# A change to a kernel

A Trainium2 kernel in raw Bass. Each change is traced through the code before it is run; then its result is given, and at the end why.

## The inputs

From the reference program:

~~~python
kernel_name = 'mk_seq_postln_d2_jaxref_r8_b38f14'
~~~

The reference program's inputs, by name, type and shape:

~~~text
L0_attn_x: float32 [1, 2048, 128]
L0_attn_w_qkv: float32 [3072, 128]
L0_attn_w_out: float32 [128, 1024]
L0_ffn_W1: float32 [128, 512]
L0_ffn_b1: float32 [512]
L0_ffn_W2: float32 [512, 128]
L0_ffn_b2: float32 [128]
L1_attn_dn_g: float32 [128]
L1_attn_dn_b: float32 [128]
L1_attn_gates_w: float32 [128, 384]
L1_attn_gates_b: float32 [384]
L1_attn_lr_w: float32 [128, 1]
L1_attn_lr_b: float32 [1]
L1_attn_out_w: float32 [128, 128]
L1_attn_out_b: float32 [128]
L1_attn_mn_g: float32 [128]
L1_attn_mn_b: float32 [128]
L1_attn_w1: float32 [128, 128]
L1_attn_b1: float32 [128]
L1_attn_w2: float32 [128, 128]
L1_attn_b2: float32 [128]
L1_ffn_routing_token: float32 [128]
L1_ffn_gamma_l: float32 [128]
L1_ffn_w1_l: float32 [64, 128]
L1_ffn_b1_l: float32 [64]
L1_ffn_w2_l: float32 [128, 64]
L1_ffn_b2_l: float32 [128]
L1_ffn_gamma_h: float32 [128]
L1_ffn_w1_h: float32 [512, 128]
L1_ffn_b1_h: float32 [512]
L1_ffn_w2_h: float32 [128, 512]
L1_ffn_b2_h: float32 [128]
~~~

## The kernel

This version passes the check below. Parts that the changes do not touch are left out, as marked.

~~~python
from contextlib import ExitStack
import numpy as np
import concourse.bass as bass
from concourse import mybir
F32 = mybir.dt.float32
F32R = mybir.dt.float32r
BF16 = mybir.dt.bfloat16
I32 = mybir.dt.int32
ALU = mybir.AluOpType
ACT = mybir.ActivationFunctionType
AX_X = mybir.AxisListType.X
P = 128
# ... lines 13 to 15 left out
def wait(eng, sem, value):
    if static(value) and value <= 0:
        return
    eng.wait_ge(sem, value)
def rope_tables(tokens, dim):
    half = dim // 2
    inv = (1.0 / 10000.0 ** (np.arange(0, dim, 2, dtype=np.float32) / np.float32(dim))).astype(np.float32)
    angle = np.outer(np.arange(tokens, dtype=np.float32), inv).astype(np.float32)
    cos, sin = np.cos(angle).T, np.sin(angle).T
    return (np.concatenate([cos] * 4).astype(np.float32),
            np.concatenate([sin, -sin, sin, -sin]).astype(np.float32))
def window_masks(blocked):
    q, j = np.arange(P)[:, None] % WINDOW, np.arange(2 * WINDOW)[None, :]
    seen = (j >= q) & (j <= q + WINDOW)
# ... lines 30 to 42 stand in the diff
    D = 64
    H = INNER // D
    NB = T // P
    G = 2
    GH = H // G
# ... lines 48 to 51 left out
    BLOCKED = -1e9
    NCH = INNER // P
    UNITS = NB * G
# ... lines 55 to 61 stand in the diff
    NF = late["b_f1"][1] - late["b_f1"][0]
    NHF = late["b_h1"][1] - late["b_h1"][0]
    LF = late["w_l1"][1] - late["w_l1"][0]
    KVW = 2 * C + 1
    WARMING = 18
# ... lines 67 to 75 stand in the diff
    DIGITS = 3
    ROUNDS = DESCENT // 2
    REBASE = (7, 14, 21, 28, 35, 42)
    LEAD = 6
    CAP = 80.0
    PIECES = [("in", 0), ("in", 1), ("out", 0), ("in", 2), ("out", 1), ("in", 3), ("out", 2), ("out", 3)]
    PIECES_EACH = 10
    BEFORE_DESCENT = 12
# ... lines 84 to 90 stand in the diff
        start = lambda i: BEFORE_DESCENT + (total - BEHIND_DESCENT - BEFORE_DESCENT) * (i - FIRST_CARRYING) // carrying
        return range(start(i), start(i + 1)) if i >= FIRST_CARRYING else range(0)
    BEHIND = range(PIECES_EACH * len(PIECES) - BEHIND_DESCENT, PIECES_EACH * len(PIECES))
    cos_np, sin_np = rope_tables(T, D)
    cos_dram = nc.inline_tensor(cos_np, name="rope_cos").ap()
    sin_dram = nc.inline_tensor(sin_np, name="rope_sin").ap()
# ... lines 97 to 103 stand in the diff
    with ExitStack() as ctx:
        scope = [ctx]
        def sb(name, shape, dt=F32):
            return scope[0].enter_context(nc.sbuf_tensor(name, shape, dt))
        def bank(name):
            return ctx.enter_context(nc.psum_tensor(name, [P, 512], F32))
        def sem(name):
            return ctx.enter_context(nc.semaphore(name))
        ident = sb("ident", [P, P])
# ... lines 113 to 115 left out
        late_tile = sb("late_tile", [P, late["end"][0]])
        W = {n: late_tile[:, a:b] for n, (a, b) in late.items() if n != "end"}
# ... lines 118 to 124 stand in the diff
        var_eps = sb("var_eps", [P, NB])
        rstd = sb("rstd", [P, NB])
# ... lines 127 to 171 left out
        ones_bf = sb("ones_bf", [P, P], BF16)
        second = ExitStack()
        scope[0] = second
# ... lines 175 to 188 stand in the diff
        g_matrix = sb("g_matrix", [P, C])
        zT = sb("zT", [P, C + 1])
# ... lines 191 to 193 left out
        weighted_keys = keys_T
# ... lines 195 to 224 left out
        tied = sb("tied", [P, NB])
        factor = sb("factor", [P, NB])
# ... lines 227 to 238 stand in the diff
        PT = bank("PT")
        VY = bank("VY")
        O_banks = ctx.enter_context(nc.psum_tensor("O", [P, 2, 512], F32))
        O_ps = O_banks[:, :, 0:PAIRS * DV].rearrange("p b (n d) -> p b n d", n=PAIRS)
        B = [S_banks[:, 0], S_banks[:, 1], QK[0][:], QK[1][:], PT[:], VY[:], O_banks[:, 0], O_banks[:, 1]]
        ld_x = [sem(f"ld_x{q}") for q in range(TG)]
        ld_ident, ld_masks, ld_wv, ld_wo = (sem("ld_" + n) for n in ("ident", "masks", "wv", "wo"))
# ... lines 246 to 282 left out
        ld_late = sem("ld_late")
# ... lines 284 to 289 left out
        channels_ps = sem("channels_ps")
        channels_kept = sem("channels_kept")
# ... lines 292 to 295 left out
        kv_ps = sem("kv_ps")
        kv_done = sem("kv_done")
# ... lines 298 to 314 stand in the diff
        transitions_ps = sem("transitions_ps")
        transitions_kept = sem("transitions_kept")
# ... lines 317 to 362 left out
        places_ps = sem("places_ps")
        score_done = sem("score_done")
# ... lines 365 to 374 stand in the diff
        delta_bias_added = sem("delta_bias_added")
        mn_tokens_ready = sem("mn_tokens_ready")
# ... lines 377 to 385 left out
        def _(sp):
            grp = lambda q: slice(GB * q, GB * q + GB)
            def load_x(q):
                sp.dma_start(x_sb[:, GB * q:GB * q + GB, :],
                             x[512 * q:512 * q + 512, :].rearrange("(n p) c -> p n c", p=P)).then_inc(ld_x[q], 16)
            def swap_halves(u, sides=(0, 2)):
                sp.wait_ge(rope_products_done, 2 * u + sides[1])
                c = slice(PAIRS * sides[0], PAIRS * sides[1])
                for r in range(0, P, D // 2):
                    other = r ^ (D // 2)
                    sp.dma_start(t_swap[other:other + D // 2, u % G, c], t_sin[r:r + D // 2, u % G, c]).then_inc(swapped[u % G], 16)
            def move_v(b):
                sp.wait_ge(qk_zeroed, 3)
                sp.wait_ge(v_kept, G * b + G)
                wait(sp, o_ps, G * b - G)
                to, own, last = v_before[:, b % 2], v_own[:, b % V_SLOTS], v_own[:, (b - 1) % V_SLOTS]
                sp.dma_start(to[32:64], own[0:32]).then_inc(v_moved[b % 2], 16)
                sp.dma_start(to[96:128], own[64:96]).then_inc(v_moved[b % 2], 16)
                sp.dma_start(to[64:96, 0], own[32:64, 0]).then_inc(v_moved[b % 2], 16)
                sp.dma_start(to[0:32, 1], own[96:128, 1]).then_inc(v_moved[b % 2], 16)
                if b > 0:
                    sp.dma_start(to[64:96, 1], last[32:64, 1]).then_inc(v_moved[b % 2], 16)
                    sp.dma_start(to[0:32, 0], last[96:128, 0]).then_inc(v_moved[b % 2], 16)
            def load_rope(h, cols):
                sp.dma_start(cos[:, cols], cos_dram[:, cols]).then_inc(ld_rope[h], 16)
                sp.dma_start(sin[:, cols], sin_dram[:, cols]).then_inc(ld_rope[h], 16)
            load_x(0)
            sp.dma_start(ident[:], ident_dram).then_inc(ld_ident, 16)
            load_rope(0, slice(0, P))
            sp.dma_start(wv[:], w_v).then_inc(ld_wv, 16)
            load_rope(1, slice(P, 4 * P))
            sp.dma_start(masks[:], mask_dram).then_inc(ld_masks, 16)
# ... lines 418 to 420 left out
            sp.dma_start(wo[:], w_o.rearrange("(n p) c -> p n c", p=P)).then_inc(ld_wo, 16)
            swap_halves(1)
            swap_halves(2)
            for u in range(UNITS):
# ... lines 425 to 428 left out
                for q in range(1, TG):
                    if u == UG * q - 7:
                        load_rope(2, slice(512 * q, 512 * q + 512))
                    if q > 1 and u == UG * q - 12:
                        load_x(q)
                if u % 2 == 1 and u // 2 in range(4, 4 + LATE_PIECES):
                    w = late["end"][0] // LATE_PIECES
                    c = slice(w * (u // 2 - 4), late["end"][0] if u // 2 == 3 + LATE_PIECES else w * (u // 2 - 3))
                    sp.dma_start(late_tile[:, c], late_weights[:, c]).then_inc(ld_late, 16)
                if u == 24:
                    sp.dma_start(rows[:].rearrange("p a c -> p (a c)"), row_vectors.unsqueeze(0).broadcast_to([P, 6 * C])).then_inc(ld_late, 16)
# ... lines 440 to 464 stand in the diff
                sp.wait_ge(share_done, q + 1)
                sp.dma_start(out_v[:, GB * q:GB * q + GB], XA[:, GB * q:GB * q + GB]).then_inc(stored, 16)
            sp.wait_ge(stored, 16 * TG)
        @block.tensor
        def _(pe):
            half = lambda u: u % G
            block_of = lambda u: slice(u // G * P, u // G * P + P)
            def project_qk(u):
                for j, w in enumerate((wq, wk)):
                    wait(pe, rope_products_done, 2 * (u - 1) + j + 1)
                    for m in range(PAIRS):
                        f = slice((PAIRS * half(u) + m) * P, (PAIRS * half(u) + m + 1) * P)
                        last = nc.tensor.matmul(QK[j][:, m * P:(m + 1) * P], w[:, f], xnT[:, block_of(u)], start=True, stop=True)
                    last.then_inc(qk_ps, 1)
            def project_v(u):
                b = u // G
                pe.wait_ge(xv_split, u // UG + 1)
                wait(pe, r1_done, u - 4)
                wait(pe, v_kept, u)
                for e in range(2):
                    tok = slice(D * e, D * e + P)
                    f = slice((half(u) * 2 + e) * GH * D // 2, (half(u) * 2 + e + 1) * GH * D // 2)
                    to = VY[:, e * GH * D // 2:(e + 1) * GH * D // 2]
# ... lines 488 to 491 left out
            def scores(u):
                pe.wait_ge(rope_done, 2 * u + 2)
                wait(pe, max_done, 2 * u)
# ... lines 495 to 502 left out
            def transpose_probs(u):
                pe.wait_ge(exp_done, 2 * u + 2)
                wait(pe, oT_done, u - 1)
# ... lines 506 to 509 left out
            def attend(u):
# ... lines 511 to 513 left out
                wait(pe, o_kept, u)
# ... lines 515 to 530 left out
            def project_out(u):
# ... lines 532 to 535 left out
                wait(pe, r1_done, u)
# ... lines 537 to 576 left out
            tok = lambda n: slice(n * P, (n + 1) * P)
            grp = lambda q: slice(q * 512, (q + 1) * 512)
            def to_channels(stage, q, src, arrived, count):
                t = stage * TG + q
                pe.wait_ge(arrived, count)
                wait(pe, channels_kept, t - 1)
# ... lines 583 to 585 left out
            pe.wait_ge(ld_late, LATE_LOADS)
            def hidden1(q):
                pe.wait_ge(channels_kept, q + 1)
                for j in range(NF):
                    n = NF * q + j
                    wait(pe, hidden_kept, n - 3)
                    nc.tensor.matmul(B[2 + j], W["w_f1"][:, tok(j)], xT[:, grp(q)], start=True,
                                     stop=True).then_inc(hidden_ps, 1)
            def out1(q):
                pe.wait_ge(hidden_kept, NF * (q + 1))
                wait(pe, ffn_added, q - 1)
                for i in range(GB):
                    for j in range(NF):
                        last = nc.tensor.matmul(B[6 + q % 2][:, tok(i)], hid[:, j, tok(GB * q + i)],
                                                W["w_f2"][:, tok(j)], start=(j == 0), stop=(j == NF - 1))
# ... lines 601 to 610 left out
            def keys_and_values(q):
                pe.wait_ge(channels_kept, TG + q + 1)
                for n in range(GB * q, GB * q + GB):
                    wait(pe, kv_done, n - 3)
                    nc.tensor.matmul(B[2 + n % 4][:, 0:KVW], xT[:, tok(n)], W["w_kv"], start=True,
                                     stop=True).then_inc(kv_ps, 1)
            def key_products(q):
                pe.wait_ge(channels_kept, 2 * TG + q + 1)
                wait(pe, gram_done, q - 1)
                for i in range(GB):
# ... lines 621 to 626 stand in the diff
                if s >= 1:
                    keys_and_values(s - 1)
            for s in range(TG + 1):
# ... lines 630 to 671 stand in the diff
                                            start=True, stop=True)
                last.then_inc(corrections_ps, 1)
            for m in range(NB // 2):
                pe.wait_ge(corrections_kept, m + 1)
                pe.wait_ge(weighted_keys_done, m // 2 + 1)
                wait(pe, transitions_kept, m - 1)
                for i in range(2):
                    n = 2 * m + i
                    nc.tensor.matmul(B[2 + m % 2][:, 256 * i:256 * i + C], corrections[:, n, 0:C], kv[:, n, 0:C],
                                     start=True, stop=True)
                    last = nc.tensor.matmul(B[2 + m % 2][:, 256 * i + C:256 * i + 256], corrections[:, n, 0:C], weighted_keys[:, n, :],
                                            start=True, stop=True)
                last.then_inc(transitions_ps, 1)
            for n in range(NB):
                last = nc.tensor.matmul(B[7][:, 0:C], weighted_keys[:, n, :], corrections[:, n, C:], start=(n == 0), stop=False,
                                        skip_group_check=True)
                if n < NB - 1:
                    wait(pe, state_kept, n - 1)
                    last = nc.tensor.matmul(B[5 + n % 2][:, 0:C], kv[:, n, 0:C], corrections[:, n, C:], start=True, stop=(n == 0),
# ... lines 691 to 716 left out
            for s in range(TG + 2):
                if s < TG:
                    to_channels(3, s, lambda n: XB[:, n, :], mn_tokens_ready, s + 1)
                if 1 <= s <= TG:
                    q = s - 1
                    pe.wait_ge(channels_kept, 3 * TG + q + 1)
                    wait(pe, mlp_hidden_kept, q - 1)
                    nc.tensor.matmul(B[2 + q % 2], W["w_m1"], xT[:, grp(q)], start=True, stop=True).then_inc(mlp_hidden_ps, 1)
                if s >= 2:
# ... lines 726 to 728 left out
                    wait(pe, mlp_added, q - 1)
# ... lines 730 to 733 left out
            def ffn_piece(p):
                side, q = PIECES[p // PIECES_EACH]
                part = p % PIECES_EACH
                half = part % 2
                if side == "in" and part < 2:
                    if half == 0:
                        pe.wait_ge(gains_folded, 2)
                        pe.wait_ge(channels_kept, 4 * TG + q + 1)
                        wait(pe, light_hidden_kept, q)
# ... lines 743 to 747 left out
                elif side == "in":
                    j = part // 2 - 1
                    n = NHF * q + j
                    if half == 0:
                        wait(pe, heavy_hidden_kept, n - 1)
# ... lines 753 to 828 left out
        def _(dve):
            count = [0]
            def chained(ins):
                count[0] += 1
                ins.then_inc(dve_step, 1)
                dve.wait_ge(dve_step, count[0])
            def rope_products(u):
                tok = slice(u // G * P, u // G * P + P)
# ... lines 837 to 875 left out
            def norm_request(src, q, meanwhile=lambda: None):
# ... lines 877 to 886 left out
                nc.vector.tensor_scalar(var_eps[:, GB * q:GB * q + GB], mean_var[:, GB * q:GB * q + GB, 1], EPS, None,
                                        ALU.add).then_inc(roots_wanted, 1)
# ... lines 889 to 895 left out
            def normalise_x(q):
                dve.wait_ge(rms_done, q + 1)
                dve.wait_ge(ld_x[q], 16)
                for n in range(GB * q, GB * q + GB):
                    nc.vector.tensor_scalar(xn[:, n, :], x_sb[:, n, :], rms[:, n:n + 1], None, ALU.mult).then_inc(x_normalised, 1)
            nc.vector.memset(v_own[:].rearrange("p s e n d -> p (s e n) d")[:, :, D:DV], 1.0).then_inc(v_ones, 1)
            grp = lambda q: slice(GB * q, GB * q + GB)
            bank4 = lambda b: B[b].rearrange("p (n c) -> p n c", n=GB)
# ... lines 904 to 941 left out
            for q in range(TG):
                dve.wait_ge(ffn_ps, q + 1)
                dve.wait_ge(x1_biased, q + 1)
                nc.vector.tensor_tensor(XC[:, grp(q)], bank4(6 + q % 2), XB[:, grp(q)], ALU.add).then_inc(ffn_added, 1)
# ... lines 946 to 950 left out
            def normalised_keys(q):
                dve.wait_ge(roots_done, roots[0] - TG + q + 1)
                nc.vector.tensor_tensor(kv[:, grp(q), 0:C], kv[:, grp(q), 0:C],
                                        rstd[:, grp(q)].unsqueeze(2).broadcast_to([P, GB, C]), ALU.mult).then_inc(keys_normalised, 1)
            roots[0] += TG
            for q in range(TG):
                for n in range(GB * q, GB * q + GB):
                    dve.wait_ge(kv_ps, n + 1)
                    nc.vector.tensor_tensor(kv[:, n, 0:KVW], B[2 + n % 4][:, 0:KVW], kv_bias_rows[:], ALU.add).then_inc(kv_done, 1)
                if q >= 2:
# ... lines 961 to 1001 stand in the diff
                    last = nc.vector.tensor_copy(state[:, 1, :], B[5][:, 0:C])
                else:
                    dve.wait_ge(state_kept, n)
                    last = nc.vector.tensor_tensor(state[:, n + 1, :], state[:, n, :], B[5 + n % 2][:, 0:C], ALU.add)
# ... lines 1006 to 1009 left out
            nc.vector.tensor_tensor(delta_bias[:], B[4][:, 0:C], row["b_do"], ALU.add).then_inc(delta_bias_kept, 1)
            for q in range(TG):
                dve.wait_ge(delta_ps, q + 1)
                dve.wait_ge(delta_bias_added, q + 1)
                nc.vector.tensor_tensor(XD[:, grp(q)], bank4(DELTA_BANKS[q]), XC[:, grp(q)], ALU.add).then_inc(delta_added, 1)
# ... lines 1015 to 1025 left out
            for q in range(TG):
                dve.wait_ge(mlp_ps, q + 1)
                dve.wait_ge(mlp_base_done, q + 1)
                nc.vector.tensor_tensor(XE[:, grp(q)], bank4(6 + q % 2), XC[:, grp(q)], ALU.add).then_inc(mlp_added, 1)
# ... lines 1030 to 1037 left out
            nc.vector.tensor_reduce(ends[:, 0:1], token_scores[:], AX_X, ALU.max).then_inc(ends_reduced, 1)
            nc.vector.tensor_reduce(ends[:, 1:2], token_scores[:], AX_X, ALU.max, apply_absolute_value=True).then_inc(ends_reduced, 1)
            def take_ffn(p):
                side, q = PIECES[p // PIECES_EACH]
                if side == "out" and p % PIECES_EACH == 1:
                    dve.wait_ge(light_ps, q + 1)
                    dve.wait_ge(light_base_done, q + 1)
                    nc.vector.tensor_tensor(XC[:, grp(q)], bank4(0), XC[:, grp(q)], ALU.add).then_inc(light_added, 1)
                if side == "out" and p % PIECES_EACH == PIECES_EACH - 1:
                    dve.wait_ge(heavy_ps, q + 1)
                    nc.vector.tensor_tensor(XE[:, grp(q)], bank4(2), spread(row["b_h2"]), ALU.add).then_inc(heavy_kept, 1)
            dve.wait_ge(endsT_ps, 1)
            chained(nc.vector.tensor_reduce(ends_max[:], B[6][0:2, 0:P], AX_X, ALU.max))
            nc.vector.tensor_scalar(ends_diagonal[:], ident[0:2, 0:2], ends_max[:], None, ALU.mult).then_inc(ends_diagonal_done, 1)
            dve.wait_ge(ends_ps, 1)
            nc.vector.tensor_scalar(base[:], B[6][:, 0:1], float(np.log(T / EFFECTIVE)), None, ALU.min).then_inc(small_done, 1)
            nc.vector.tensor_copy(digit[:], B[6][:, 1:2]).then_inc(small_done, 1)
            dve.wait_ge(small_done, 2)
            nc.vector.tensor_scalar(args[:], token_scores[:], base[:], CAP, ALU.subtract, ALU.min).then_inc(arguments_ready, 1)
# ... lines 1057 to 1151 left out
        def _(act):
# ... lines 1153 to 1179 left out
            def keep_xnT(q):
                act.wait_ge(xT_ps, q + 1)
                nc.scalar.copy(xnT[:, 512 * q:512 * q + 512], PT[:]).then_inc(xT_kept, 1)
# ... lines 1183 to 1224 left out
            grp = lambda q: slice(q * 512, (q + 1) * 512)
            bank4 = lambda b: B[b].rearrange("p (n c) -> p n c", n=GB)
            def from_transposes(stage, q, dst, scale=None, bias=None):
                t = stage * TG + q
                act.wait_ge(channels_ps, t + 1)
                if scale is None:
                    nc.scalar.copy(dst[:, grp(q)], B[t % 2]).then_inc(channels_kept, 1)
                else:
                    nc.scalar.activation(dst[:, grp(q)], B[t % 2], ACT.Identity, bias=bias, scale=scale).then_inc(channels_kept, 1)
            act.wait_ge(ld_late, LATE_LOADS)
# ... lines 1235 to 1250 left out
            def key_squares(q):
                for n in range(GB * q, GB * q + GB):
                    act.wait_ge(kv_done, n + 1)
                    last = nc.scalar.activation(XD[:, n, :], kv[:, n, 0:C], ACT.Square, accum_out=var_eps[:, n:n + 1])
# ... lines 1255 to 1262 left out
            khT_flat = keys_T[:].rearrange("p n c -> p (n c)")
            for s in range(TG + 1):
                if s < TG:
                    from_transposes(2, s, khT_flat)
# ... lines 1267 to 1279 stand in the diff
            for m in range(NB // 2):
                act.wait_ge(transitions_ps, m + 1)
                nc.scalar.mul(transitions[:, 2 * m:2 * m + 2], B[2 + m % 2].rearrange("p (n c) -> p n c", n=2), -1.0).then_inc(transitions_kept, 1)
            act.wait_ge(z_ps, 1)
            nc.scalar.copy(zT[:], B[2][:, 0:C + 1]).then_inc(z_kept, 1)
            act.wait_ge(z_kept, 1)
            nc.scalar.copy(z_bias[:], zT[:, C:C + 1].broadcast_to([P, C])).then_inc(z_kept, 1)
            act.wait_ge(e_ps, 1)
            nc.scalar.copy(e_matrix[:], B[3][:, 0:C]).then_inc(e_kept, 1)
            for s in range(TG + 1):
                if s < TG:
                    from_transposes(3, s, xT, W["mn_g"], W["mn_b"])
                if s >= 1:
                    act.wait_ge(mlp_hidden_ps, s)
                    nc.scalar.activation(hid[:, 0, grp(s - 1)], B[2 + (s - 1) % 2], ACT.Relu,
                                         bias=W["m_b1"]).then_inc(mlp_hidden_kept, 1)
            def activate(p):
                side, q = PIECES[p // PIECES_EACH]
                part = p % PIECES_EACH
                if side == "in" and part == 1:
                    act.wait_ge(light_hidden_ps, q + 1)
                    nc.scalar.activation(light[0:LF, grp(q)], B[5][0:LF, :], ACT.Gelu, bias=W["b_l1"][0:LF]).then_inc(light_hidden_kept, 1)
# ... lines 1302 to 1352 left out
        def _(pool):
            def rope_sum(u):
                h = u % G
                if u >= G:
                    pool.wait_ge(scores_done, u - G + 1)
                    pool.wait_ge(rope_done, 2 * (u - G) + 2)
                    nc.gpsimd.tensor_tensor(qk[:, h, PAIRS:, 0:WINDOW], qk[:, h, PAIRS:, P:P + WINDOW], zeros[:],
                                            ALU.add).then_inc(k_tail_kept, 1)
                pool.wait_ge(rope_products_done, 2 * u + 2)
                pool.wait_ge(swapped[h], 64 * (u // G + 1) + (64 if h == 0 else 0))
                wait(pool, k_tail_kept, u - G + 1)
                for j in range(2):
                    c = slice(PAIRS * j, PAIRS * j + PAIRS)
                    nc.gpsimd.tensor_tensor(qk[:, h, c, WINDOW:WINDOW + P], t_cos[:, h, c], t_swap[:, h, c],
                                            ALU.add).then_inc(rope_done, 1)
# ... lines 1368 to 1373 left out
            def inverse_rms(k, n0, n1):
                pool.wait_ge(squares_done, k)
                nc.gpsimd.tensor_scalar(mean2[:, n0:n1], stat[:, n0:n1], 1.0 / C, 1e-6, ALU.mult,
                                        ALU.add).then_inc(mean_squares_done, 1)
# ... lines 1378 to 1392 left out
            grp = lambda q: slice(GB * q, GB * q + GB)
            spread = lambda v: v.unsqueeze(1).broadcast_to([P, GB, C])
            roots = [0]
            def inverse_root(q):
                roots[0] += 1
                pool.wait_ge(roots_wanted, roots[0])
                nc.gpsimd.tensor_tensor(rstd[:, grp(q)], var_eps[:, grp(q)], minus_half[:, grp(q)], ALU.pow).then_inc(roots_done, 1)
            def second_root(q, op, bound):
                pool.wait_ge(roots_done, roots[0])
                v = own_variance[:, grp(q)]
                pooled(nc.gpsimd.tensor_tensor(v, mean_var[:, grp(q), 1], rstd[:, grp(q)], ALU.mult))
                pooled(nc.gpsimd.tensor_tensor(v, v, rstd[:, grp(q)], ALU.mult))
                pooled(nc.gpsimd.tensor_scalar(v, v, bound, None, op))
                nc.gpsimd.tensor_tensor(rstd2[:, grp(q)], v, minus_half[:, grp(q)], ALU.pow).then_inc(second_roots_done, 1)
# ... lines 1407 to 1413 left out
            pool.wait_ge(ld_late, LATE_LOADS)
            for q in range(TG):
# ... lines 1416 to 1421 stand in the diff
            for q in range(TG):
                inverse_root(q)
# ... lines 1424 to 1430 stand in the diff
            pool.wait_ge(delta_bias_kept, 1)
            for q in range(TG):
                nc.gpsimd.tensor_tensor(XC[:, grp(q)], XA[:, grp(q)], spread(delta_bias[:]), ALU.add).then_inc(delta_bias_added, 1)
            def mlp_base(q):
                pool.wait_ge(delta_added, q + 1)
                nc.gpsimd.tensor_tensor(XC[:, grp(q)], XD[:, grp(q)], XE[:, grp(q)], ALU.add).then_inc(mlp_base_done, 1)
# ... lines 1437 to 1449 left out
            for q in range(TG):
                nc.gpsimd.tensor_tensor(XC[:, grp(q)], XA[:, grp(q)], spread(row["b_l2"]), ALU.add).then_inc(light_base_done, 1)
# ... lines 1452 to 1504 left out
~~~

## The check

Each version is built for the chip and then run in the instruction-level simulator with its race detector on. The run must end, and the outputs must be finite and agree with the reference within bounds. A version can fail by a data race, a semaphore race, a deadlock, NaN or inf, wrong values, a read of memory that it has not written, or a refusal by the build. The simulator fills memory that was never written with NaN and refuses most reads of bytes that still belong to an earlier tile.

## Change 1, to the kernel above

~~~diff
--- before.py
+++ after.py
@@ -30,13 +30,12 @@
     begins = seen & ((np.arange(P)[:, None] >= WINDOW) | (j >= WINDOW))
     out = np.stack([np.where(begins, 0.0, blocked), np.where(seen, 0.0, blocked)])
     return out.transpose(1, 0, 2).copy()
-def level_masks(size, levels):
-    i, j = np.arange(P)[:, None], np.arange(P)[None, :]
-    out = []
-    for _ in range(levels):
-        out.append((i // (2 * size) == j // (2 * size)) & (i // size < j // size))
-        size *= 2
-    return np.stack(out).astype(np.float32).transpose(1, 0, 2).copy()
+def level_masks(square, levels):
+    i, j = np.arange(P)[:, None] % square, np.arange(square)[None, :]
+    below = [(i // (2 * z) == j // (2 * z)) & (j // z < i // z) for z in (1 << l for l in range(levels))]
+    above = [(i // (2 * z) == j // (2 * z)) & (i // z < j // z) for z in (1 << l for l in range(levels))]
+    out = np.stack([-1.0 * below[0], -1.0 * above[0]] + [1.0 * m for m in above[1:]])
+    return out.astype(np.float32).transpose(1, 0, 2).copy()
 def build(nc, x, w_q, w_k, w_v, w_o, late_weights, row_vectors, kv_bias, out, late):
     T, C = x.shape
     INNER = w_v.shape[1]
@@ -55,7 +54,7 @@
     UG = 4 * G
     V_SLOTS = 3
     LATE_PIECES = 8
-    LATE_LOADS = 16 * (LATE_PIECES + 5)
+    LATE_LOADS = 16 * (LATE_PIECES + 6)
     TG = T // 512
     GB = NB // TG
     XT_STEP = {UG * q - 6: q for q in range(1, TG)}
@@ -67,9 +66,11 @@
     RSQ_LAST = 5 * TG
     VECTOR_SHARE = 1
     DELTA_BANKS = (6, 7, 5, 4)
-    SUB = 16
-    NSUB = P // SUB
-    NLEV = 3
+    SQ = 32
+    NSQ = P // SQ
+    DOUBLINGS = 4
+    NLEV = DOUBLINGS + 2
+    TASKS = NLEV * TG
     HEAVY = 128
     EFFECTIVE = HEAVY * 9.0 / 8.0
     DESCENT = 50
@@ -84,7 +85,7 @@
     FIRST_CARRYING = 2
     BEHIND_DESCENT = 2 * PIECES_EACH
     EPS = 1e-5
-    assert SUB << NLEV == P and GB * TG == NB and NSUB * NB == P
+    assert 2 << DOUBLINGS == SQ and GB * TG == NB
     def pieces_in(i):
         total = PIECES_EACH * len(PIECES)
         carrying = DESCENT - 1 - FIRST_CARRYING
@@ -97,7 +98,8 @@
     mask_np = window_masks(BLOCKED).astype(np.float32)
     mask_dram = nc.inline_tensor(mask_np, name="window_masks").ap()
     ident_dram = nc.inline_tensor(np.eye(P, dtype=np.float32), name="identity_f").ap()
-    level_dram = nc.inline_tensor(level_masks(SUB, NLEV), name="level_masks").ap()
+    level_dram = nc.inline_tensor(level_masks(SQ, DOUBLINGS + 1), name="level_masks").ap()
+    squares_dram = nc.inline_tensor(np.tile(np.eye(SQ, dtype=np.float32), (NSQ, 1)), name="identity_squares").ap()
     before_dram = nc.inline_tensor(np.triu(np.ones((P, P), np.float32), 1), name="tokens_before").ap()
     digit_np = (4.0 ** -np.arange(ROUNDS)[:, None] * (1 + np.arange(DIGITS))).astype(np.float32)
     digit_dram = nc.inline_tensor(digit_np.reshape(-1), name="digit_constants").ap()
@@ -118,7 +120,8 @@
         rows = sb("rows", [P, 6, C])
         row = {n: rows[:, i, :] for i, n in enumerate(("b_f2", "b_do", "b_m2", "b_l2", "b_h2", "token"))}
         kv_bias_rows = sb("kv_bias_rows", [P, KVW])
-        level_mask = sb("level_mask", [P, NLEV, P])
+        level_mask = sb("level_mask", [P, DOUBLINGS + 2, SQ])
+        ident_squares = sb("ident_squares", [P, SQ])
         before = sb("before", [P, P])
         digit_units = sb("digit_units", [P, ROUNDS, DIGITS])
         bn_parts = sb("bn_parts", [P, NB, 6])
@@ -175,14 +178,13 @@
         kv = sb("kv", [P, NB, KVW + 3])
         keys_T = sb("keys_T", [P, NB, C])
         gram = sb("gram", [P, NB, P])
-        diagonal_blocks = sb("diagonal_blocks", [P, 2 * SUB * SUB // 2 + SUB])
-        block_inverses = sb("block_inverses", [P, 2 * SUB * SUB // 2 + SUB])
-        prod = sb("prod", [P, (SUB // 2) ** 3])
-        lower_left = sb("lower_left", [P, SUB // 2, SUB // 2])
-        quarters_T = sb("quarters_T", [P, NLEV, NB, P])
+        masked = sb("masked", [P, NB, DOUBLINGS + 2, SQ])
+        inv_squares = sb("inv_squares", [P, NB, 2, SQ])
+        rest = sb("rest", [P, NB, SQ])
+        minus_bx = sb("minus_bx", [P, NB, SQ])
+        minus_bx2 = sb("minus_bx2", [P, NB, 2 * SQ])
+        first_half = sb("first_half", [P, NB, 2 * SQ])
         invT = sb("invT", [P, NB, P])
-        inv = sb("inv", [P, NB, P])
-        bx = sb("bx", [P, NB, P])
         transitions = sb("transitions", [P, NB, 2 * C])
         state = sb("state", [P, NB, C])
         corrections = sb("corrections", [P, NB, 2 * C])
@@ -227,12 +229,6 @@
         tie_totals = sb("tie_totals", [NB, P])
         sel = sb("sel", [P, NB])
         score = sb("score", [P, NB])
-        STRIDE = SUB * P + SUB
-        gram_flat = nc.dram_tensor("gram_dram", [NB, NSUB * STRIDE], F32).ap()
-        inverse_flat = nc.dram_tensor("inverse_dram", [NB, NSUB * STRIDE], F32).ap()
-        tiles_of = lambda t: t[:, 0:P * P].rearrange("n (r k) -> r n k", r=P)
-        blocks_of = lambda t: (t.rearrange("n (j a) -> (n j) a", j=NSUB)[:, 0:SUB * P]
-                               .rearrange("b (r k) -> b r k", r=SUB)[:, :, 0:SUB])
         S_banks = ctx.enter_context(nc.psum_tensor("S", [P, 2, 512], F32))
         S = S_banks[:, :, 0:PAIRS * KEYS].rearrange("p e (m k) -> p e m k", m=PAIRS)
         QK = [bank("QK0"), bank("QK1")]
@@ -298,17 +294,15 @@
         keys_normalised = sem("keys_normalised")
         gram_ps = sem("gram_ps")
         gram_done = sem("gram_done")
-        blocks_loaded = sem("blocks_loaded")
-        blocks_inverted = sem("blocks_inverted")
-        inverses_loaded = [sem(f"inverses_loaded{q}") for q in range(TG)]
-        zeros_kept = sem("zeros_kept")
-        quarters_masked = sem("quarters_masked")
+        diagonal_ps = sem("diagonal_ps")
+        levels_masked = sem("levels_masked")
+        squares_begun = sem("squares_begun")
         bx_ps = sem("bx_ps")
-        bx_kept = sem("bx_kept")
-        updates_ps = sem("updates_ps")
-        inverses_updated = sem("inverses_updated")
+        rest_kept = sem("rest_kept")
         inverse_ps = sem("inverse_ps")
         inverse_kept = sem("inverse_kept")
+        first_placed = sem("first_placed")
+        squares_placed = sem("squares_placed")
         corrections_ps = sem("corrections_ps")
         corrections_kept = sem("corrections_kept")
         weighted_keys_done = sem("weighted_keys_done")
@@ -365,10 +359,7 @@
         out_ready = sem("out_ready")
         zeroed = sem("zeroed")
         gains_folded = sem("gains_folded")
-        blocks_kept = sem("blocks_kept")
-        inverses_kept = sem("inverses_kept")
         x2_ready = sem("x2_ready")
-        identity_set = sem("identity_set")
         small_done = sem("small_done")
         constants_set = sem("constants_set")
         mlp_bias_added = sem("mlp_bias_added")
@@ -440,25 +431,11 @@
                 if u == 25:
                     sp.dma_start(kv_bias_rows[:], kv_bias.unsqueeze(0).broadcast_to([P, KVW])).then_inc(ld_late, 16)
                     sp.dma_start(level_mask[:], level_dram).then_inc(ld_late, 16)
+                    sp.dma_start(ident_squares[:], squares_dram).then_inc(ld_late, 16)
                 if u == 26:
                     sp.dma_start(before[:], before_dram).then_inc(ld_late, 16)
                     sp.dma_start(digit_units[:].rearrange("p r k -> p (r k)"),
                                  digit_dram.unsqueeze(0).broadcast_to([P, ROUNDS * DIGITS])).then_inc(ld_late, 16)
-            sp.wait_ge(zeroed, 1)
-            sp.dma_start(tiles_of(inverse_flat), invT[:]).then_inc(zeros_kept, 16)
-            for q in range(TG):
-                sp.wait_ge(gram_done, q + 1)
-                sp.dma_start(tiles_of(gram_flat)[:, grp(q)], gram[:, grp(q)]).then_inc(blocks_kept, 16)
-            sp.wait_ge(blocks_kept, 16 * TG)
-            sp.dma_start(diagonal_blocks[:, 0:SUB * SUB].rearrange("b (r k) -> b r k", r=SUB),
-                         blocks_of(gram_flat)).then_inc(blocks_loaded, 16)
-            sp.wait_ge(blocks_inverted, 1)
-            sp.wait_ge(zeros_kept, 16)
-            sp.dma_start(blocks_of(inverse_flat),
-                         block_inverses[:, 0:SUB * SUB].rearrange("b (k r) -> b k r", k=SUB)).then_inc(inverses_kept, 16)
-            sp.wait_ge(inverses_kept, 16)
-            for q in range(TG):
-                sp.dma_start(invT[:, grp(q)], tiles_of(inverse_flat)[:, grp(q)]).then_inc(inverses_loaded[q], 16)
             out_v = out.rearrange("(n p) c -> p n c", p=P)
             for q in range(TG):
                 sp.wait_ge(out_ready, q + 1)
@@ -621,6 +598,14 @@
                     n = GB * q + i
                     last = nc.tensor.matmul(B[6 + q % 2][:, tok(i)], keys_T[:, n, :], keys_T[:, n, :], start=True, stop=True)
                 last.then_inc(gram_ps, 1)
+            def diagonal_squares(q):
+                pe.wait_ge(kv_done, NB)
+                for n in range(GB * q, GB * q + GB):
+                    for r in range(NSQ):
+                        rows = slice(SQ * r, SQ * r + SQ)
+                        last = nc.tensor.matmul(B[2 + q][rows, SQ * (n % GB):SQ * (n % GB) + SQ], keys_T[:, n, rows],
+                                                keys_T[:, n, rows], start=True, stop=True)
+                last.then_inc(diagonal_ps, 1)
             for s in range(TG + 1):
                 if s < TG:
                     to_channels(1, s, lambda n: XB[:, n, :], tokens_ready, s + 1)
@@ -630,42 +615,70 @@
                 if s < TG:
                     to_channels(2, s, lambda n: kv[:, n, 0:C], keys_normalised, s + 1)
                 if s >= 1:
+                    diagonal_squares(s - 1)
                     key_products(s - 1)
-            pe.wait_ge(gram_done, TG)
-            pe.wait_ge(inverses_kept, 16)
-            for _ in range(WARMING):
-                nc.tensor.matmul(B[2][:, 0:P], ones_bf[:], ones_bf[:], start=True, stop=True)
-            for l in range(NLEV):
-                for q in range(TG):
-                    t = l * TG + q
-                    if l == 0:
-                        pe.wait_ge(inverses_loaded[q], 16)
+            square = lambda r: slice(SQ * r, SQ * r + SQ)
+            def left_products(t):
+                l, q = t // TG, t % TG
+                to = B[2 + t % 2]
+                if l == 0:
+                    pe.wait_ge(squares_begun, q + 1)
+                else:
+                    pe.wait_ge(inverse_kept, t - TG + 1)
+                wait(pe, rest_kept, t - 1)
+                if l < DOUBLINGS:
+                    for n in range(GB * q, GB * q + GB):
+                        for r in range(NSQ):
+                            last = nc.tensor.matmul(to[square(r), square(n % GB)], masked[square(r), n, 2 + l, :],
+                                                    inv_squares[square(r), n, 0, :], start=True, stop=True)
+                elif l == DOUBLINGS:
+                    pe.wait_ge(gram_done, q + 1)
+                    for n in range(GB * q, GB * q + GB):
+                        for r in (0, 2):
+                            last = nc.tensor.matmul(to[square(r + 1), square(n % GB)], gram[square(r), n, square(r + 1)],
+                                                    inv_squares[square(r), n, 0, :], start=True, stop=True)
+                else:
+                    pe.wait_ge(first_placed, q + 1)
+                    for n in range(GB * q, GB * q + GB):
+                        last = nc.tensor.matmul(to[2 * SQ:P, 2 * SQ * (n % GB):2 * SQ * (n % GB) + 2 * SQ],
+                                                gram[0:2 * SQ, n, 2 * SQ:P], first_half[0:2 * SQ, n, :], start=True, stop=True)
+                last.then_inc(bx_ps, 1)
+            def right_products(t):
+                l, q = t // TG, t % TG
+                to = B[t % 2]
+                both = to[:, 0:GB * 2 * SQ].rearrange("p (n s c) -> p n s c", n=GB, s=2)
+                pe.wait_ge(rest_kept, t + 1)
+                wait(pe, inverse_kept, t - 1)
+                if l == NLEV - 1:
+                    pe.wait_ge(squares_placed, q + 1)
+                for n in range(GB * q, GB * q + GB):
+                    if l < DOUBLINGS:
+                        for r in range(NSQ):
+                            nc.tensor.matmul(both[square(r), n % GB, 0, :], inv_squares[square(r), n, 1, :],
+                                             rest[square(r), n, :], start=True, stop=True)
+                        for r in range(NSQ):
+                            last = nc.tensor.matmul(both[square(r), n % GB, 1, :], rest[square(r), n, :],
+                                                    inv_squares[square(r), n, 1, :], start=True, stop=True)
+                    elif l == DOUBLINGS:
+                        for r in (0, 2):
+                            last = nc.tensor.matmul(both[square(r), n % GB, 1, :], minus_bx[square(r + 1), n, :],
+                                                    inv_squares[square(r + 1), n, 1, :], start=True, stop=True)
+                        last = nc.tensor.matmul(both[square(1), n % GB, 0, :], inv_squares[square(1), n, 1, :],
+                                                minus_bx[square(1), n, :], start=True, stop=True)
                     else:
-                        pe.wait_ge(inverses_updated, (l - 1) * TG + q + 1)
-                    wait(pe, inverse_kept, t - 1)
-                    for i in range(GB):
-                        last = nc.tensor.transpose(B[q % 2][:, tok(i)], invT[:, GB * q + i, :], ident[:])
-                    last.then_inc(inverse_ps, 1)
-                pe.wait_ge(quarters_masked, l + 1)
-                for q in range(TG):
-                    t = l * TG + q
-                    pe.wait_ge(inverse_kept, t + 1)
-                    wait(pe, bx_kept, t - 1)
-                    for i in range(GB):
-                        n = GB * q + i
-                        last = nc.tensor.matmul(B[2 + q % 2][:, tok(i)], quarters_T[:, l, n, :], inv[:, n, :], start=True, stop=True)
-                    last.then_inc(bx_ps, 1)
-                for q in range(TG):
-                    t = l * TG + q
-                    pe.wait_ge(bx_kept, t + 1)
-                    wait(pe, inverses_updated, t - 1)
-                    for i in range(GB):
-                        n = GB * q + i
-                        last = nc.tensor.matmul(B[6 + q % 2][:, tok(i)], bx[:, n, :], invT[:, n, :], start=True, stop=True)
-                    last.then_inc(updates_ps, 1)
+                        last = nc.tensor.matmul(to[0:2 * SQ, 2 * SQ * (n % GB):2 * SQ * (n % GB) + 2 * SQ],
+                                                minus_bx2[2 * SQ:P, n, :], invT[2 * SQ:P, n, 2 * SQ:P], start=True, stop=True)
+                last.then_inc(inverse_ps, 1)
+            pe.wait_ge(channels_kept, 3 * TG)
+            for t in range(TASKS + 1):
+                if t < TASKS:
+                    left_products(t)
+                if t >= 1:
+                    right_products(t - 1)
             for m in range(NB // 2):
                 wait(pe, corrections_kept, m - 1)
-                pe.wait_ge(inverses_updated, (NLEV - 1) * TG + m // 2 + 1)
+                pe.wait_ge(inverse_kept, (NLEV - 1) * TG + m // 2 + 1)
+                pe.wait_ge(squares_placed, m // 2 + 1)
                 for i in range(2):
                     n = 2 * m + i
                     last = nc.tensor.matmul(B[m % 2][:, 256 * i:256 * i + 256], invT[:, n, :], kv[:, n, 0:2 * C],
@@ -961,41 +974,28 @@
                     normalised_keys(q - 2)
             normalised_keys(TG - 2)
             normalised_keys(TG - 1)
-            HALF = SUB // 2
-            halves_of = lambda t: t[:].rearrange("p (h a) -> p h a", h=2)
-            square = lambda t: t[:, 0:SUB * SUB].rearrange("p (c r) -> p c r", c=SUB)
-            l_half, l_all, x_all = halves_of(diagonal_blocks), square(diagonal_blocks), square(block_inverses)
-            x_half = halves_of(block_inverses)[:, :, 0:HALF * SUB].rearrange("p h (c r) -> p h c r", c=HALF)
-            prod3 = prod[:].rearrange("p (a b c) -> p a b c", a=HALF, b=HALF)
-            nc.vector.memset(block_inverses[:], 0.0).then_inc(identity_set, 1)
-            dve.wait_ge(identity_set, 1)
-            nc.vector.memset(block_inverses[:, 0:SUB * SUB:SUB + 1], 1.0).then_inc(identity_set, 1)
-            dve.wait_ge(gram_done, TG)
-            nc.vector.tensor_tensor(quarters_T[:, 0], gram[:], level_mask[:, 0:1, :].broadcast_to([P, NB, P]), ALU.mult).then_inc(quarters_masked, 1)
-            dve.wait_ge(blocks_loaded, 16)
-            dve.wait_ge(identity_set, 2)
-            for i in range(1, HALF):
-                part = prod[:, 0:2 * i * i].rearrange("p (h c j) -> p h c j", h=2, c=i)
-                chained(nc.vector.tensor_tensor(part, l_half[:, :, SUB * i:SUB * i + i].unsqueeze(2).broadcast_to([P, 2, i, i]),
-                                                x_half[:, :, 0:i, 0:i], ALU.mult))
-                chained(nc.vector.tensor_reduce(x_half[:, :, 0:i, i], part, AX_X, ALU.add, negate=True))
-            cube = lambda v, d: v.unsqueeze(d).broadcast_to([P, HALF, HALF, HALF])
-            chained(nc.vector.tensor_tensor(prod3, cube(l_all[:, HALF:, 0:HALF], 1), cube(x_all[:, 0:HALF, 0:HALF], 2), ALU.mult))
-            chained(nc.vector.tensor_reduce(lower_left[:], prod3, AX_X, ALU.add))
-            chained(nc.vector.tensor_tensor(prod3, cube(x_all[:, HALF:, HALF:].rearrange("p j r -> p r j"), 1),
-                                            cube(lower_left[:], 2), ALU.mult))
-            nc.vector.tensor_reduce(x_all[:, 0:HALF, HALF:], prod3, AX_X, ALU.add, negate=True).then_inc(blocks_inverted, 1)
-            for l in range(1, NLEV):
-                nc.vector.tensor_tensor(quarters_T[:, l], gram[:], level_mask[:, l:l + 1, :].broadcast_to([P, NB, P]),
-                                        ALU.mult).then_inc(quarters_masked, 1)
-            for q in range(TG):
-                nc.vector.tensor_tensor(weighted_keys[:, grp(q)], kv[:, grp(q), 0:C],
-                                        kv[:, grp(q), 2 * C:2 * C + 1].broadcast_to([P, GB, C]), ALU.mult).then_inc(weighted_keys_done, 1)
-            for l in range(NLEV):
-                for q in range(TG):
-                    t = l * TG + q
-                    dve.wait_ge(updates_ps, t + 1)
-                    nc.vector.tensor_tensor(invT[:, grp(q)], invT[:, grp(q)], bank4(6 + q % 2), ALU.subtract).then_inc(inverses_updated, 1)
+            packed = lambda b: B[b][:, 0:GB * SQ].rearrange("p (n c) -> p n c", n=GB)
+            for q in range(TG):
+                dve.wait_ge(diagonal_ps, q + 1)
+                nc.vector.tensor_tensor(masked[:, grp(q)], packed(2 + q).unsqueeze(2).broadcast_to([P, GB, DOUBLINGS + 2, SQ]),
+                                        level_mask[:].unsqueeze(1).broadcast_to([P, GB, DOUBLINGS + 2, SQ]), ALU.mult).then_inc(levels_masked, 1)
+                dve.wait_ge(levels_masked, q + 1)
+                nc.vector.tensor_tensor(inv_squares[:, grp(q)], masked[:, grp(q), 0:2],
+                                        ident_squares[:].unsqueeze(1).unsqueeze(1).broadcast_to([P, GB, 2, SQ]),
+                                        ALU.add).then_inc(squares_begun, 1)
+            for t in range(TASKS):
+                l, q = t // TG, t % TG
+                dve.wait_ge(bx_ps, t + 1)
+                if l < DOUBLINGS:
+                    last = nc.vector.tensor_tensor(rest[:, grp(q)], ident_squares[:].unsqueeze(1).broadcast_to([P, GB, SQ]),
+                                                   packed(2 + t % 2), ALU.subtract)
+                elif l == DOUBLINGS:
+                    last = nc.vector.tensor_scalar(minus_bx[:, grp(q)], packed(2 + t % 2), -1.0, None, ALU.mult)
+                else:
+                    last = nc.vector.tensor_scalar(minus_bx2[2 * SQ:P, grp(q)],
+                                                   B[2 + t % 2][2 * SQ:P, 0:GB * 2 * SQ].rearrange("p (n c) -> p n c", n=GB),
+                                                   -1.0, None, ALU.mult)
+                last.then_inc(rest_kept, 1)
             for n in range(NB - 1):
                 dve.wait_ge(state_ps, n + 1)
                 if n == 0:
@@ -1267,13 +1267,21 @@
                 if s >= 1:
                     act.wait_ge(gram_ps, s)
                     nc.scalar.copy(gram[:, GB * s - GB:GB * s], bank4(6 + (s - 1) % 2)).then_inc(gram_done, 1)
-            for l in range(NLEV):
-                for q in range(TG):
-                    act.wait_ge(inverse_ps, l * TG + q + 1)
-                    nc.scalar.copy(inv[:, GB * q:GB * q + GB], bank4(q % 2)).then_inc(inverse_kept, 1)
-                for q in range(TG):
-                    act.wait_ge(bx_ps, l * TG + q + 1)
-                    nc.scalar.copy(bx[:, GB * q:GB * q + GB], bank4(2 + q % 2)).then_inc(bx_kept, 1)
+            for t in range(TASKS):
+                l, q = t // TG, t % TG
+                n = slice(GB * q, GB * q + GB)
+                both = B[t % 2][:, 0:GB * 2 * SQ].rearrange("p (n s c) -> p n s c", n=GB, s=2)
+                act.wait_ge(inverse_ps, t + 1)
+                if l < DOUBLINGS:
+                    last = nc.scalar.copy(inv_squares[:, n], both)
+                elif l == DOUBLINGS:
+                    nc.scalar.copy(first_half[SQ:2 * SQ, n, 0:SQ], both[SQ:2 * SQ, :, 0])
+                    nc.scalar.copy(invT[2 * SQ:3 * SQ, n, 3 * SQ:P], both[2 * SQ:3 * SQ, :, 1])
+                    last = nc.scalar.copy(invT[0:SQ, n, SQ:2 * SQ], both[0:SQ, :, 1])
+                else:
+                    last = nc.scalar.copy(invT[0:2 * SQ, n, 2 * SQ:P],
+                                          B[t % 2][0:2 * SQ, 0:GB * 2 * SQ].rearrange("p (n c) -> p n c", n=GB))
+                last.then_inc(inverse_kept, 1)
             for m in range(NB // 2):
                 act.wait_ge(corrections_ps, m + 1)
                 nc.scalar.copy(corrections[:, 2 * m:2 * m + 2], B[m % 2].rearrange("p (n c) -> p n c", n=2)).then_inc(corrections_kept, 1)
@@ -1416,6 +1424,7 @@
                 pool.wait_ge(x1_ready, q + 1)
                 nc.gpsimd.tensor_tensor(XB[:, grp(q)], XA[:, grp(q)], spread(row["b_f2"]), ALU.add).then_inc(x1_biased, 1)
             nc.gpsimd.memset(invT[:], 0.0).then_inc(zeroed, 1)
+            nc.gpsimd.memset(first_half[0:SQ, :, SQ:2 * SQ], 0.0).then_inc(zeroed, 1)
             nc.gpsimd.memset(ones[:], 1.0).then_inc(constants_set, 1)
             nc.gpsimd.memset(ones_bf[:], 1.0).then_inc(constants_set, 1)
             nc.gpsimd.memset(inverse_k[:], 1.0 / EFFECTIVE).then_inc(constants_set, 1)
@@ -1424,7 +1433,21 @@
                 second_root(q, ALU.add, EPS)
             for q in range(TG):
                 inverse_root(q)
-            pool.wait_ge(weighted_keys_done, TG)
+            pool.wait_ge(gram_ps, TG)
+            pool.wait_ge(diagonal_ps, TG)
+            for q in range(TG):
+                nc.gpsimd.tensor_tensor(weighted_keys[:, grp(q)], kv[:, grp(q), 0:C],
+                                        kv[:, grp(q), 2 * C:2 * C + 1].broadcast_to([P, GB, C]), ALU.mult).then_inc(weighted_keys_done, 1)
+            pool.wait_ge(zeroed, 2)
+            before_joining = (DOUBLINGS - 1) * TG
+            for q in range(TG):
+                pool.wait_ge(inverse_kept, before_joining + q + 1)
+                nc.gpsimd.tensor_copy(first_half[0:SQ, grp(q), 0:SQ], inv_squares[0:SQ, grp(q), 0])
+                nc.gpsimd.tensor_copy(first_half[SQ:2 * SQ, grp(q), SQ:2 * SQ], inv_squares[SQ:2 * SQ, grp(q), 0]).then_inc(first_placed, 1)
+                for r in (3, 2, 1, 0):
+                    rows = slice(SQ * r, SQ * r + SQ)
+                    last = nc.gpsimd.tensor_copy(invT[rows, grp(q), rows], inv_squares[rows, grp(q), 1])
+                last.then_inc(squares_placed, 1)
             for q in range(TG):
                 nc.gpsimd.tensor_tensor(XE[:, grp(q)], XA[:, grp(q)], spread(row["b_m2"]), ALU.add).then_inc(mlp_bias_added, 1)
             pool.wait_ge(mlp_bias_added, TG)
~~~

### Trace

1. Hunks in the diff's order.
   - `level_masks`: now one 32-column square; DRAM mask stack.
   - `LATE_LOADS`: 13 to 14 loads, semaphore `ld_late`.
   - Constants: `SQ`, `NSQ`, `DOUBLINGS`, `NLEV`, `TASKS`; new assert.
   - DRAM: `squares_dram` added. SBUF: `level_mask` reshaped, `ident_squares` added; `masked`, `inv_squares`, `rest`, `minus_bx`, `minus_bx2`, `first_half` replace block buffers, `inv`, `bx`, `quarters_T`.
   - DRAM scratch views removed; semaphores renamed.
   - SP: one load added, the DRAM round trip removed.
   - PE: `diagonal_squares` into banks 2..5, then `left_products` (banks 2, 3), `right_products` (banks 0, 1); the `corrections` waits change.
   - DVE: masking, `rest`, negations; block inversion and `weighted_keys` removed.
   - ACT: copies into `inv_squares`, `first_half`, `invT`.
   - Pool: a memset, `weighted_keys`, placing copies.

2. Sizes. The old assert `NSUB * NB == P` with NSUB = 8 gives NB = 16, so T = 2048, TG = 4, GB = 4. New: NSQ = 4, NLEV = 6, TASKS = 24. `2 << 4 == 32` holds.

3. Loads and masks. `late_tile` gives 8 loads; rows, kv_bias_rows, level_mask, ident_squares, before and digit_units give 6. 14 × 16 equals `LATE_LOADS`. `level_masks(32, 5)` stacks two negated masks and `above[1:]`, four masks: six, as `DOUBLINGS + 2` demands. These agree.

4. `diagonal_squares(q)` outputs. For r = 0..3 it writes partitions 32r..32r+31 of `B[2 + q]`, columns 32·(n % 4). Each matmul is its own group with `start=True`; the Trainium skill's PSUM page says such a start clears bits over bank and quadrant, not data, so neighbouring columns keep their sums. Banks 2..5 were last read by DVE in the `kv_done` adds; `pe.wait_ge(kv_done, NB)` covers all sixteen. The bank side closes.

5. `diagonal_squares(q)` inputs. It reads `keys_T[:, n, rows]` for the group's four n. ACT writes them: `from_transposes(2, s, khT_flat)` does `nc.scalar.copy(dst[:, grp(q)], B[t % 2]).then_inc(channels_kept, 1)` with t = 8 + q, so group q is there once `channels_kept` is 9 + q. Which wait on PE demands that before the read?
   - In the loop, s = 1: `to_channels(2, 1, ...)` has t = 9 and `wait(pe, channels_kept, t - 1)`, value 8. Value 9 is needed for group 0.
   - Its `pe.wait_ge(arrived, count)` is `keys_normalised >= 2`, incremented by DVE in `normalised_keys`, which waits only on `roots_done`; nothing there follows ACT's copy of stage 2.
   - Then `diagonal_squares(0)` runs with only `kv_done >= 16`, a DVE count finished earlier.
   - `key_products(0)` does have `pe.wait_ge(channels_kept, 2 * TG + q + 1)`, value 9, but it is called after `diagonal_squares(0)`.

6. Middle and last trips. At s = 3, `to_channels` waits for 10, while group 2 needs 11. The preceding `key_products(1)` waited for 10 and for `gram_done` 0. At s = 4 there is no `to_channels`; the preceding `key_products(2)` waited for 11 and `gram_done >= 1`, while group 3 needs 12. ACT issues the copy of group 1 before the first gram copy, so `gram_done >= 1` orders only up to that copy. Each trip is one copy short. Lines 583 to 585 inside `to_channels` are not printed; on the printed waits the stage needs only the previous bank free. So ACT's write of `keys_T` and PE's read of the same bytes have no order: a read-after-write across engines.

7. Continuing: `left_products`. Task 0 writes bank 2 after `squares_begun >= 1`, so DVE has read the diagonal there; task 1 writes bank 3 after value 2. Task 2 reuses bank 2 after `rest_kept >= 1`. `masked` and `inv_squares` come from DVE before `squares_begun`. Later `inv_squares` come from ACT, waited as `inverse_kept >= t - 3`. Closed.

8. `right_products` start: `channels_kept >= 12` frees banks 0 and 1; `rest_kept >= t + 1` gives the operand; `inverse_kept >= t - 1` frees the bank used by task t - 2. Row tiles for one output quadrant: at level 4, square 0's output comes from rows of square 1, but squares 1 and 2 write other quadrants. Level 0 to 3 tiles sit on the diagonal of the array, distinct quadrants each. Closed.

9. Handover to `corrections`. Task 22 outputs to bank 0, task 23 to bank 1; ACT copies them out at `inverse_kept` 23 and 24. Correction m = 0 writes `B[0]` after `inverse_kept >= 20 + 0 + 1` = 21. Does `right_products(23)` just before strengthen that? It waits for 22 only, for `rest_kept >= 24`, a DVE count, and for `squares_placed >= 4`, which depends on `inverse_kept` 16. So the bank of task 22 may still be under ACT's read when PE overwrites it; m = 1 in bank 1 has the same gap with task 23. The PSUM page warns that two engines in one bank and quadrant collide. A second unordered pair.

10. Pool. `weighted_keys` aliases `keys_T`; `gram_ps >= 4` and `diagonal_ps >= 4` come after all reads of it. `zeroed >= 2` covers both memsets, and `inverse_kept >= 12 + q + 1` covers the level-3 result before the copies. `first_half[32:64, 0:32]` comes from ACT, before `inverse_kept` 17 + q, which level 5's left product awaits. Operands are SBUF, legal for Pool.

11. Weighing. No cyclic wait shows in the printed lines. A missing order exists at every q in step 5 and at the corrections in step 9; the former is met first. In a slow ACT case unwritten `keys_T` bytes could also be read, but the unordered pair itself is there on every schedule. The forecast is a data race, on `keys_T` between ACT's copy and the diagonal products.

Verdict before the run: it fails with a data race (chance of passing: 4 in 100).

### Result

The version failed with a data race.

~~~text
RaceCondition: Single-core race (core 0)
READ(keys_T) without proper synchronization with prior op WRITE(keys_T) which is Activation instruction #443, but this READ is only synchronized with Activation instructions through #434.
Prior Instruction I-8660 : ACT TensorCopy wait:S[channels_ps]>=9 out=[dt.float32@keys_T_set:[[2048, 128], [1, 512]]] in=[dt.float32@S_set:[[1024, 128], [1, 512]]]  update:S[channels_kept]++1
Current Instruction I-4078 :  PE Matmult wait:S[kv_done]>=16 out=[dt.float32@QK0_set:[[512, 32], [1, 32]]] in=[dt.float32@keys_T_set:[[2048, 128], [1, 32]], dt.float32@keys_T_set:[[2048, 128], [1, 32]]] start_tensor_calc=True stop_tensor_calc=True tile_size=(128, 32) tile_position=(0, 0) 
~~~

## Trying a fix

Step 5 found it: ACT #443, the first `keys_T` copy (`channels_ps` >= 9), races PE I-4078, which waits only for `kv_done` >= 16. The squares need `channels_kept` at `2 * TG + q + 1`. Step 9's gap, banks 0 and 1 before the corrections, needs `inverse_kept` at `TASKS`.

~~~diff
--- before.py
+++ after.py
@@ -601,4 +601,5 @@
             def diagonal_squares(q):
                 pe.wait_ge(kv_done, NB)
+                pe.wait_ge(channels_kept, 2 * TG + q + 1)
                 for n in range(GB * q, GB * q + GB):
                     for r in range(NSQ):
@@ -678,5 +679,5 @@
             for m in range(NB // 2):
                 wait(pe, corrections_kept, m - 1)
-                pe.wait_ge(inverse_kept, (NLEV - 1) * TG + m // 2 + 1)
+                pe.wait_ge(inverse_kept, TASKS)
                 pe.wait_ge(squares_placed, m // 2 + 1)
                 for i in range(2):
~~~

Counts 9 to 12 put each diagonal product after ACT's copy of its group; `key_products` already waits for the same counts, so no cycle arises. Count 24 puts both correction banks after ACT's reads of tasks 22 and 23, and ACT reaches it before needing any correction. The remaining risk is a fault the first stop hid: memory shared through left-out scopes, or a numerical limit in the new products. Chance of passing: 82 in 100.

The patched version failed with a data race.

~~~text
RaceCondition: Serialization hazard (Pool instruction with Q7 core 2 reading SBUF partitions 32-47 then Pool instruction with Q7 core 0 reading SBUF partitions 32-47): the earlier instruction is Pool instruction #154 and engine Pool is only synchronized with Pool instructions through #150 when the current instruction issues; two Q7 cores both reading, or both writing, the same 16 SBUF partitions at the same time can corrupt data and hang the Pool engine (seen on trn2 hardware). Make the Pool engine wait for the earlier instruction's completion before it issues the current one.
Earlier instruction:
I-9298 :  PL TensorTensor out=[dt.float32@keys_T_set+1536:[[2048, 128], [1, 512]]] in=[dt.float32@kv_set+3120:[[4160, 128], [260, 4], [1, 128]], dt.float32@kv_set+3376:[[4160, 128], [260, 4], [0, 128]]] op=AluOpType.mult  update:S[weighted_keys_done]++1
Current instruction:
[cut]
~~~

### A second try, on top of the first

The `keys_T` race is gone; the first try's cause held, and a hazard it hid now shows. I-9298, Pool #154, writes from `keys_T_set+1536`: the `weighted_keys` product of q = 3. Its four are #151 to #154; Pool is synchronised only through #150. The current instruction's text is cut, but core 0 reading partitions 32-47 fits the copy from `inv_squares[SQ:2 * SQ, grp(q), 0]`, whose cores count from partition 32. Full-height products put core 2 there. The change moved these products to Pool ahead of those copies, with only `zeroed` and `inverse_kept` waits between. A wait for `weighted_keys_done` at TG supplies completion. The same slip follows the copies: the `XE` addition with `b_m2` is full-height, so `squares_placed` at TG must precede it. Among themselves the 32-partition copies, starting at multiples of 32, keep one core per 16 partitions.

~~~diff
--- before.py
+++ after.py
@@ -1441,4 +1441,5 @@
                                         kv[:, grp(q), 2 * C:2 * C + 1].broadcast_to([P, GB, C]), ALU.mult).then_inc(weighted_keys_done, 1)
             pool.wait_ge(zeroed, 2)
+            pool.wait_ge(weighted_keys_done, TG)
             before_joining = (DOUBLINGS - 1) * TG
             for q in range(TG):
@@ -1450,4 +1451,5 @@
                     last = nc.gpsimd.tensor_copy(invT[rows, grp(q), rows], inv_squares[rows, grp(q), 1])
                 last.then_inc(squares_placed, 1)
+            pool.wait_ge(squares_placed, TG)
             for q in range(TG):
                 nc.gpsimd.tensor_tensor(XE[:, grp(q)], XA[:, grp(q)], spread(row["b_m2"]), ALU.add).then_inc(mlp_bias_added, 1)
~~~

Four products increment `weighted_keys_done` and four groups increment `squares_placed`, so both waits reach TG = 4 from Pool instructions already issued, and no cycle can arise. They separate the 32-partition copies from full-height work on either side; within the copies the core assignment agrees. What remains is a hidden fault further on: aliasing through left-out scopes, or wrong values. Chance of passing: 85 in 100.

The patched version passed the check.

The pass confirms the patch as a whole: the `keys_T` order and the Pool order hold in the simulator; it was not run on a chip. It cures the faults. The `TASKS` wait and the closing `squares_placed` wait were not tested alone. For m = 0 count 23 would free bank 0, so 24 also holds it for task 23's copy.

## Why change 1 failed

The deciding rule, from the first message and the code, is that a PE read of bytes ACT wrote needs a wait reaching that ACT instruction. Before the change `key_products` was the first PE reader of `keys_T`, and its own wait protected it. The Trainium skill's overview says engines run in parallel and unsynced access to one memory is a real hazard, so a chip could read old bytes too.

The second rule comes from the second message: program order on Pool does not hold back a Q7 core while another core still works on the same 16 partitions. The cores are counted from the operand's start partition, so a full-height instruction and one starting at partition 32 give those partitions to different cores and, where both read or both write them, need a completion wait or an explicit drain between them. The hazard is real on trn2. Before the change DVE computed `weighted_keys`, and these partial-height copies on Pool did not exist.

The trace in hindsight. The forecast of a data race was right, and step 5 decided it. Step 6 extends the same shortfall to later groups; no run stopped there. Steps 5 and 6 lean on unprinted lines of `to_channels`, flagged there; the message settles group 0. Step 9's second fault recounts: task 22's bank is free at `inverse_kept` 23, while PE has waited for 22 at most. The patched version waits for `TASKS`, 24; no run shows that fault.

Step 10 weighed Pool's data and counts but not which Q7 core serves which partitions. That omission hid the fault the second run met, and the first try's forecast did not name it among its risks either.

To carry over. When a new reader is inserted ahead of an existing one, check that the count the old reader waited for is also reached before the new one. In a software-pipelined loop, compare the bank-reuse wait with the count the newest copy produces.
